# A change to a kernel

A Trainium2 kernel in raw Bass. Each change is traced through the code before it is run; then its result is given, and at the end why.

## The inputs

The reference program's inputs, by name, type and shape:

~~~text
r_dense_x: float32 [2048, 128]
ids: int32 [2048, 26]
tbl_0: float32 [1250, 128]
tbl_1: float32 [125000, 128]
tbl_2: float32 [1000, 128]
tbl_3: float32 [1000, 128]
tbl_4: float32 [12500, 128]
tbl_5: float32 [1250, 128]
tbl_6: float32 [12500, 128]
tbl_7: float32 [12500, 128]
tbl_8: float32 [1250, 128]
tbl_9: float32 [1250, 128]
tbl_10: float32 [12500, 128]
tbl_11: float32 [12500, 128]
tbl_12: float32 [1250, 128]
tbl_13: float32 [12500, 128]
tbl_14: float32 [1000, 128]
tbl_15: float32 [1000, 128]
tbl_16: float32 [12500, 128]
tbl_17: float32 [1000, 128]
tbl_18: float32 [12500, 128]
tbl_19: float32 [1250, 128]
tbl_20: float32 [1250, 128]
tbl_21: float32 [1250, 128]
tbl_22: float32 [1000, 128]
tbl_23: float32 [1000, 128]
tbl_24: float32 [1250, 128]
tbl_25: float32 [1000, 128]
W_top1: float32 [479, 512]
b_top1: float32 [512]
W_top2: float32 [512, 256]
b_top2: float32 [256]
W_top3: float32 [256, 1]
~~~

## The kernel

This version passes the check below.

~~~python
from contextlib import ExitStack
import numpy as np
import concourse.bass as bass
from concourse import mybir
F32 = mybir.dt.float32
F32R = mybir.dt.float32r
I32 = mybir.dt.int32
ALU = mybir.AluOpType
ACT = mybir.ActivationFunctionType
P = 128
D = 128
TABLES = 26
F = TABLES + 1
HID1, HID2 = 512, 256
HALF = 2 * P
TILES, HALVES = 16, 8
VROWS, SPRAYED = 125, 112
CHUNKS = [8] * 8 + [10]
KEPT = len(CHUNKS)
ALWAYS = KEPT - 1
LOOKED_UP_LAST = (1, 2, 4)
CHUNK_AT = [sum(CHUNKS[:n]) for n in range(KEPT + 1)]
UNIT = 2
HOTS = 10
IDS = 3
IDS_ROWS = 32
PAIRS = ALWAYS // 2
LAST = PAIRS
PAIR = [range(2 * p, min(2 * p + 2, KEPT)) for p in range(PAIRS + 1)]
WHOLE_FIRST = 4
SPLIT_AT = {n: i for i, n in enumerate([*range(WHOLE_FIRST, ALWAYS), *range(WHOLE_FIRST), ALWAYS])}
SIZES = sorted(set(CHUNKS))
ROW_NO_AT = {n: sum(SIZES[:i]) for i, n in enumerate(SIZES)}
GATHERED = TABLES - ALWAYS
GROUP_SIZES = (4, 4, 4, 4, 2)
TURNS = len(GROUP_SIZES)
GROUPS = [range(sum(GROUP_SIZES[:n]), sum(GROUP_SIZES[:n + 1])) for n in range(TURNS)]
ROWS = 14
FEATS = 2
FPAD = 32
FOUR = 3 * FPAD + F
BATCH = 8
BATCHES = 4
WIDTH = 3
RECTS = [(3, 5), (6, 8), (9, 11), (12, 14), (15, 18), (18, 20), (21, 24), (24, 26), (1, 2)]
RECT_AT = [sum(x[1] for x in RECTS[:n]) for n in range(len(RECTS))]
LAST_BY_SP, LAST_BY_ACT, LAST_BY_POOL = (0, 1, 2), (3, 4, 8), (5, 6, 7)
ZP_CHUNKS = 4
PACK = 16 * len(RECTS)
OUTS = 7
def pairs_in(h):
    return PAIRS + (h in LOOKED_UP_LAST)
def group_of(t, n):
    group = GROUPS[n]
    return range(group.start, group.stop - (n == TURNS - 1 and t // 2 in LOOKED_UP_LAST))
GATHERS = [(t, n, f) for t in range(TILES) for n in range(TURNS) for f in group_of(t, n)]
GATHER_AT = {(t, f): i for i, (t, n, f) in enumerate(GATHERS)}
def feat_turns():
    order = [("ids", 0, n) for n in range(PAIRS)]
    for n in range(PAIRS):
        order += [("pair", 0, n), ("tile", 0, n)]
    order += [("tile", 0, PAIRS), ("ids", 1, 0), ("ids", 1, 1)]
    for t in range(1, TILES):
        h = t // 2
        if t % 2 == 0:
            order += [("tile", t, 0), ("pair", h, 2), ("tile", t, 1), ("ids", h + 1, 0), ("tile", t, 2),
                      ("ids", h + 1, 1), ("pair", h, 3), ("tile", t, 3), ("pair", h, LAST), ("tile", t, 4)]
        elif h + 1 < HALVES:
            order += [("tile", t, 0), ("tile", t, 1), ("ids", h + 1, 2), ("tile", t, 2), ("pair", h + 1, 0),
                      ("tile", t, 3), ("ids", h + 1, 3), ("pair", h + 1, 1), ("tile", t, 4), ("ids", h + 1, LAST)]
        else:
            order += [("tile", t, n) for n in range(TURNS)]
    return {x: n for n, x in enumerate(x for x in order if x[0] == "tile" or x[1] < HALVES and x[2] < pairs_in(x[1]))}
FEAT_AT = feat_turns()
def ids_before(h):
    return sum(pairs_in(i) for i in range(h))
def units_before(h, n):
    return (sum(CHUNK_AT[PAIR[pairs_in(i) - 1].stop] for i in range(h)) + CHUNK_AT[n]) // UNIT
def row_at(t, f):
    return GATHER_AT[t, f] % ROWS
def turns_before(t, f):
    at = GATHER_AT[t, f] - ROWS
    return 0 if at < 0 else TURNS * GATHERS[at][0] + GATHERS[at][1] + 1
def landed(t, n):
    return 16 * sum(len(group_of(i, n)) for i in range(t % 2, t + 1, 2))
def bass_dlrm_tower(nc, dense_t, ids_gathered, ids_kept, gathered, kept, w1, b1, w2, b2, w3, out):
    with ExitStack() as ctx:
        def sb(name, shape, dt=F32):
            return ctx.enter_context(nc.sbuf_tensor(name, shape, dt))
        def lo(name, shape):
            at = (nc.sbuf_base + 31) // 32 * 32
            part = ctx.enter_context(nc.sbuf_tensor(name, shape, F32R, align_bytes=32))
            return part, nc.alloc_sbuf_tensor_at(f"{name}_before", shape, F32, offset=at)
        def pb(name, shape):
            return ctx.enter_context(nc.psum_tensor(name, shape, F32))
        def sem(name):
            return ctx.enter_context(nc.semaphore(name))
        ident, ident_r = sb("ident", [P, P]), sb("ident_r", [P, PAIRS + 1], F32R)
        row_int, row_no = sb("row_int", [P, sum(SIZES)], I32), sb("row_no", [P, sum(SIZES)])
        table_hi = sb("table_hi", [VROWS, CHUNK_AT[KEPT], D], F32R)
        table_lo, table = lo("table_lo", [VROWS, CHUNK_AT[KEPT], D])
        ids_now = sb("ids_now", [P, TILES, GATHERED], I32)
        rows = sb("rows", [P, ROWS, D])
        at = (nc.sbuf_base + 31) // 32 * 32
        ids_few_no = ctx.enter_context(nc.sbuf_tensor("ids_few_no", [P, 2, HALF], F32R, align_bytes=32))
        ids_few = nc.alloc_sbuf_tensor_at("ids_few", [IDS_ROWS, 2, HALF], I32, offset=at)
        ids_all = sb("ids_all", [P, IDS, 2, HALF])
        hot = sb("hot", [P, HOTS, UNIT, HALF], F32R)
        dense = sb("dense", [P, HALF])
        feat = [sb(f"feat{i}", [P, P * FPAD]) for i in range(FEATS)]
        stage = sb("stage", [P, KEPT, P])
        z = sb("z", [P, TABLES, P])
        zp_hi = sb("zp_hi", [P, ZP_CHUNKS, HALF], F32R)
        zp_lo, zp = zip(*[lo(f"zp_lo{i}", [P, ZP_CHUNKS, HALF]) for i in range(2)])
        w1_hi = sb("w1_hi", [P, ZP_CHUNKS, HID1], F32R)
        w1_lo, w1_sb = lo("w1_lo", [P, ZP_CHUNKS, HID1])
        w2_hi = sb("w2_hi", [P, HID1 // P, HID2], F32R)
        w2_lo, w2_sb = lo("w2_lo", [P, HID1 // P, HID2])
        w3_sb = sb("w3_sb", [P, HID2 // P])
        b1_sb = sb("b1_sb", [P, HID1 // P])
        b2_sb = sb("b2_sb", [P, HID2 // P])
        hid1_hi = sb("hid1_hi", [P, HID1 // P, HALF], F32R)
        hid1_lo, hid1 = lo("hid1_lo", [P, HID1 // P, HALF])
        hid2 = sb("hid2", [P, HID2 // P, HALF])
        y = hid2[0:1, 0, :]
        ps_feat = [pb(f"ps_feat{i}", [P, 512]) for i in range(2)]
        ps_gram = [pb(f"ps_gram{i}", [P, BATCH, P]) for i in range(2)]
        ps_mlp = [pb(f"ps_mlp{i}", [P, 512]) for i in range(2)]
        constants_set = sem("constants_set")
        ident_ready = sem("ident_ready")
        row_no_ready = sem("row_no_ready")
        pads_ready = sem("pads_ready")
        weights_landed = sem("weights_landed")
        biases_landed = sem("biases_landed")
        weights_hi, weights_split = sem("weights_hi"), sem("weights_split")
        table_landed = [sem(f"table_landed{n}") for n in range(KEPT)]
        hi_ready, lo_ready = sem("hi_ready"), sem("lo_ready")
        ids_landed = sem("ids_landed")
        rows_landed = [[sem(f"rows_landed{i}_{n}") for n in range(TURNS)] for i in range(2)]
        ids_few_landed, ids_few_ready = sem("ids_few_landed"), sem("ids_few_ready")
        ids_spread = sem("ids_spread")
        dense_landed, dense_put = sem("dense_landed"), sem("dense_put")
        hot_built, hot_free = sem("hot_built"), sem("hot_free")
        turned, emptied = sem("turned"), sem("emptied")
        unstaged = sem("unstaged")
        gram_done = sem("gram_done")
        z_by_act, z_by_dve = sem("z_by_act"), sem("z_by_dve")
        packed = [sem(f"packed{i}") for i in range(4)]
        packed_by_pool = sem("packed_by_pool")
        packed_dense = [sem(f"packed_dense{i}") for i in range(2)]
        zp_hi_ready, zp_lo_ready = sem("zp_hi_ready"), sem("zp_lo_ready")
        hid1_hi_ready, hid1_lo_ready = sem("hid1_hi_ready"), sem("hid1_lo_ready")
        mlp_done, mlp_copied = sem("mlp_done"), sem("mlp_copied")
        y_written = sem("y_written")
        last_gram = ps_gram[0][:].rearrange("p (i a) b -> p i (a b)", i=2)
        block = ctx.enter_context(nc.Block())
        def mlp_bank(at):
            n = at - OUTS * (HALVES - 1)
            return ps_feat[n] if n in (0, 1) else last_gram[:, n - 2, :] if n in (2, 3) else ps_mlp[at % 2]
        def slots(p):
            return (GATHERED - 1, GATHERED) if p == LAST else (GATHERED + PAIR[p].start, GATHERED + PAIR[p].stop)
        def feature(t, first, stop):
            return feat[t % FEATS][:].rearrange("d (c j f) -> d f j c", j=4, f=FPAD)[:, first:stop, :, :]
        def by_group(x):
            return x.rearrange("d f (j c) -> d f j c", j=4)
        def load_table(eng, n):
            x = kept[n].rearrange("(p c) d -> p (c d)", c=CHUNKS[n])
            for rows_of in (slice(0, SPRAYED), slice(SPRAYED, VROWS)):
                eng.dma_start(table[rows_of, CHUNK_AT[n]:CHUNK_AT[n + 1], :].rearrange("p c d -> p (c d)"),
                              x[rows_of, :]).then_inc(table_landed[n], 16)
        def pack_rects(eng, t, rects, done=None):
            h, q = t // 2, 32 * (t % 4)
            eng.wait_ge(z_by_act, BATCHES * (t + 1))
            eng.wait_ge(z_by_dve, BATCHES * (t + 1))
            for i in rects:
                (g, height), at = RECTS[i], RECT_AT[i]
                eng.dma_start(zp[h % 2][at:at + height, 0:WIDTH, P * (t % 2):P * (t % 2 + 1)],
                              z[q:q + height, g - 1:g - 1 + WIDTH, :]).then_inc(done or packed[t % 4], 16)
        @block.sync
        def _(sp):
            def load_ids(h):
                if h > 0:
                    sp.wait_ge(ids_spread, ids_before(h))
                sp.dma_start(ids_few[:], ids_kept[:, h * HALF:(h + 1) * HALF].rearrange("(p k) s -> p k s", k=2)
                             ).then_inc(ids_few_landed, 16)
            def load_dense(h):
                if h > 0:
                    sp.wait_ge(dense_put, 2 * h)
                sp.dma_start(dense[:], dense_t[:, h * HALF:(h + 1) * HALF]).then_inc(dense_landed, 16)
            def pack(t):
                h = t // 2
                if t % 2 == 0:
                    if h >= 2:
                        sp.wait_ge(mlp_done, OUTS * (h - 2) + HID1 // P)
                    sp.dma_start(zp[h % 2][:, ZP_CHUNKS - 1, :], dense_t[:, h * HALF:(h + 1) * HALF]
                                 ).then_inc(packed_dense[h % 2], 16)
                pack_rects(sp, t, range(len(RECTS)) if t < TILES - 1 else LAST_BY_SP)
            load_ids(0)
            for n in range(ALWAYS):
                load_table(sp, n)
            load_dense(0)
            sp.dma_start(w1_sb[:], w1).then_inc(weights_landed, 16)
            sp.dma_start(w2_sb[:], w2.rearrange("(k p) m -> p k m", p=P)).then_inc(weights_landed, 16)
            sp.dma_start(w3_sb[:], w3).then_inc(biases_landed, 16)
            sp.dma_start(b1_sb[:], b1).then_inc(biases_landed, 16)
            sp.dma_start(b2_sb[:], b2).then_inc(biases_landed, 16)
            load_ids(1)
            load_dense(1)
            load_table(sp, ALWAYS)
            for t in range(2, TILES + 2):
                h = t // 2
                more = h + 1 < HALVES
                if t % 2 == 0 and more:
                    load_ids(h + 1)
                pack(t - 2)
                if t % 2 == 1 and more:
                    load_dense(h + 1)
        @block.gpsimd
        def _(pool):
            for n in SIZES:
                nc.gpsimd.iota(row_int[:, ROW_NO_AT[n]:ROW_NO_AT[n] + n], [[1, n]], base=0, channel_multiplier=n
                               ).then_inc(row_no_ready, 1)
            pool.wait_ge(constants_set, 1)
            nc.gpsimd.affine_select(out=ident[:], in_=ident[:], compare_op=ALU.not_equal, fill=1.0, base=0,
                                    pattern=[[-1, P]], channel_multiplier=1).then_inc(ident_ready, 1)
            pool.wait_ge(ids_landed, 16)
            for t in range(TILES):
                for n in range(TURNS):
                    group = group_of(t, n)
                    if turns_before(t, group[-1]) > 0:
                        pool.wait_ge(turned, turns_before(t, group[-1]))
                    for f in group:
                        nc.gpsimd.indirect_dma_start(
                            rows[:, row_at(t, f), :], None, gathered[f],
                            bass.IndirectOffsetOnAxis(ap=ids_now[:, t, f:f + 1], axis=0),
                        ).then_inc(rows_landed[t % 2][n], 16)
            pack_rects(pool, TILES - 1, LAST_BY_POOL, packed_by_pool)
        @block.tensor
        def _(pe):
            def bank_free(at):
                if at >= 2:
                    pe.wait_ge(emptied, at - 1)
            def turn(t, n):
                at = FEAT_AT["tile", t, n]
                pe.wait_ge(rows_landed[t % 2][n], landed(t, n))
                bank_free(at)
                for k, f in enumerate(group_of(t, n)):
                    mm = nc.tensor.transpose(ps_feat[at % 2][:, k * P:(k + 1) * P], rows[:, row_at(t, f), :], ident[:])
                mm.then_inc(turned, 1)
            def spread_ids(h, p):
                if h >= HALVES or p >= pairs_in(h):
                    return
                at = FEAT_AT["ids", h, p]
                if p == 0:
                    pe.wait_ge(ids_few_ready, h + 1)
                bank_free(at)
                n = len(PAIR[p])
                nc.tensor.matmul(ps_feat[at % 2][:, 0:HALF * n], ident_r[:, p:p + 1].broadcast_to([P, P]),
                                 ids_few_no[:, 0:n, :].rearrange("p k s -> p (k s)"), start=True, stop=True
                                 ).then_inc(ids_spread, 1)
            def look_up(h, p):
                if h >= HALVES or p >= pairs_in(h):
                    return
                at = FEAT_AT["pair", h, p]
                bank_free(at)
                for k, n in enumerate(PAIR[p]):
                    result = ps_feat[at % 2][:, k * HALF:(k + 1) * HALF]
                    whole = h == 0 and n < WHOLE_FIRST
                    if whole:
                        pe.wait_ge(table_landed[n], 16 * 2)
                    elif h <= 1 or p == LAST:
                        pe.wait_ge(lo_ready, SPLIT_AT[n] + 1)
                    for i in range(CHUNKS[n] // UNIT):
                        u = units_before(h, n) + i
                        pe.wait_ge(hot_built, u + 1)
                        for c in range(UNIT):
                            ch = UNIT * i + c
                            first, last = ch == 0, ch == CHUNKS[n] - 1
                            columns = hot[0:VROWS, u % HOTS, c, :]
                            if whole:
                                mm = nc.tensor.matmul(result, table[:, CHUNK_AT[n] + ch, :], columns.bitcast(F32),
                                                      start=first, stop=last)
                            else:
                                nc.tensor.matmul(result, table_hi[:, CHUNK_AT[n] + ch, :], columns,
                                                 start=first, stop=False)
                                mm = nc.tensor.matmul(result, table_lo[:, CHUNK_AT[n] + ch, :], columns,
                                                      start=False, stop=last)
                        mm.then_inc(hot_free, 1)
            def products(t, b):
                x = feat[t % FEATS]
                if b == 0:
                    pe.wait_ge(emptied, max(FEAT_AT["tile", t, TURNS - 1], FEAT_AT["pair", t // 2, pairs_in(t // 2) - 1]) + 1)
                    pe.wait_ge(dense_put, t + 1)
                    if t % 2 == 1:
                        pe.wait_ge(unstaged, t // 2 + 1)
                    if t < FEATS:
                        pe.wait_ge(pads_ready, FEATS)
                at = BATCHES * t + b
                if at >= 2:
                    pe.wait_ge(z_by_act, at - 1)
                    pe.wait_ge(z_by_dve, at - 1)
                for c in range(BATCH):
                    four = x[:, P * (BATCH * b + c):P * (BATCH * b + c + 1)]
                    mm = nc.tensor.matmul(ps_gram[at % 2][0:FOUR, c, 0:4 * F], four[:, 0:FOUR],
                                          four.rearrange("d (j f) -> d j f", f=FPAD)[:, :, 0:F], start=True, stop=True)
                mm.then_inc(gram_done, 1)
            def split_matmuls(at, w_hi, w_lo, x_hi, x_lo, n):
                if at >= 2:
                    pe.wait_ge(mlp_copied, at - 1)
                for c in range(ZP_CHUNKS):
                    for k, (w, x) in enumerate([(w_hi, x_hi), (w_hi, x_lo), (w_lo, x_hi)]):
                        mm = nc.tensor.matmul(ps_mlp[at % 2][:, 0:HALF], w[:, c, n * P:(n + 1) * P], x[:, c, :],
                                              start=(c == 0 and k == 0), stop=(c == ZP_CHUNKS - 1 and k == 2))
                mm.then_inc(mlp_done, 1)
            def three(at, w_hi, w_lo, x_hi, x_lo, n, c, first, last):
                for k, (w, x) in enumerate([(w_hi, x_hi), (w_hi, x_lo), (w_lo, x_hi)]):
                    mm = nc.tensor.matmul(mlp_bank(at)[:, 0:HALF], w[:, c, n * P:(n + 1) * P], x[:, c, :],
                                          start=(first and k == 0), stop=(last and k == 2))
                return mm
            def last_layer1_dense():
                h = HALVES - 1
                pe.wait_ge(zp_lo_ready, h + 1)
                pe.wait_ge(emptied, len(FEAT_AT))
                for n in range(HID1 // P):
                    if n == 2:
                        pe.wait_ge(z_by_act, BATCHES * TILES - 1)
                        pe.wait_ge(z_by_dve, BATCHES * TILES - 1)
                    three(OUTS * h + n, w1_hi, w1_lo, zp_hi, zp_lo[h % 2], n, ZP_CHUNKS - 1, True, False)
            def last_layer1():
                h = HALVES - 1
                pe.wait_ge(zp_hi_ready, h + 3)
                for n in range(HID1 // P):
                    result, columns = mlp_bank(OUTS * h + n)[:, 0:HALF], slice(n * P, (n + 1) * P)
                    for c in range(ZP_CHUNKS - 1):
                        for w in (w1_hi, w1_lo):
                            nc.tensor.matmul(result, w[:, c, columns], zp_hi[:, c, :], start=False, stop=False)
                    if n == 0:
                        pe.wait_ge(zp_lo_ready, h + 3)
                    for c in range(ZP_CHUNKS - 1):
                        mm = nc.tensor.matmul(result, w1_hi[:, c, columns], zp_lo[h % 2][:, c, :],
                                              start=False, stop=c == ZP_CHUNKS - 2)
                    mm.then_inc(mlp_done, 1)
            def last_layer2():
                h = HALVES - 1
                at = OUTS * h + HID1 // P
                for c in range(HID1 // P):
                    pe.wait_ge(hid1_lo_ready, HID1 // P * h + c + 1)
                    if c == 0:
                        pe.wait_ge(mlp_copied, OUTS * h)
                    for n in range(HID2 // P):
                        mm = three(at + n, w2_hi, w2_lo, hid1_hi, hid1_lo, n, c, c == 0, c == HID1 // P - 1)
                        if c == HID1 // P - 1:
                            mm.then_inc(mlp_done, 1)
            def layer1(h, n):
                if h < 0:
                    return
                if n == 0:
                    pe.wait_ge(zp_lo_ready, h + 1)
                    if h == 0:
                        pe.wait_ge(weights_split, 1)
                split_matmuls(OUTS * h + n, w1_hi, w1_lo, zp_hi, zp_lo[h % 2], n)
            def layer2(h, n):
                if h < 0:
                    return
                if n == 0:
                    pe.wait_ge(hid1_lo_ready, HID1 // P * (h + 1))
                    if h == 0:
                        pe.wait_ge(weights_split, 2)
                split_matmuls(OUTS * h + HID1 // P + n, w2_hi, w2_lo, hid1_hi, hid1_lo, n)
            def layer3(h):
                if h < 0:
                    return
                if h == 0:
                    pe.wait_ge(biases_landed, 16 * 3)
                at = OUTS * h + OUTS - 1
                pe.wait_ge(mlp_copied, at)
                for c in range(HID2 // P):
                    mm = nc.tensor.matmul(mlp_bank(at)[0:1, 0:HALF], w3_sb[:, c:c + 1], hid2[:, c, :],
                                          start=(c == 0), stop=(c == HID2 // P - 1))
                mm.then_inc(mlp_done, 1)
            def even(t):
                h = t // 2
                products(t - 1, 0)
                turn(t, 0)
                products(t - 1, 1)
                look_up(h, 2)
                turn(t, 1)
                products(t - 1, 2)
                spread_ids(h + 1, 0)
                turn(t, 2)
                products(t - 1, 3)
                spread_ids(h + 1, 1)
                look_up(h, 3)
                turn(t, 3)
                look_up(h, LAST)
                layer2(h - 2, 0)
                turn(t, 4)
                layer2(h - 2, 1)
            def odd(t):
                h = t // 2
                products(t - 1, 0)
                turn(t, 0)
                products(t - 1, 1)
                layer3(h - 2)
                products(t - 1, 2)
                turn(t, 1)
                spread_ids(h + 1, 2)
                products(t - 1, 3)
                layer1(h - 1, 0)
                turn(t, 2)
                look_up(h + 1, 0)
                layer1(h - 1, 1)
                turn(t, 3)
                spread_ids(h + 1, 3)
                layer1(h - 1, 2)
                look_up(h + 1, 1)
                turn(t, 4)
                layer1(h - 1, 3)
                spread_ids(h + 1, LAST)
            def last_odd(t):
                h = t // 2
                products(t - 1, 0)
                turn(t, 0)
                products(t - 1, 1)
                layer3(h - 2)
                products(t - 1, 2)
                turn(t, 1)
                products(t - 1, 3)
                layer1(h - 1, 0)
                turn(t, 2)
                for n in range(1, HID1 // P):
                    layer1(h - 1, n)
                turn(t, 3)
                turn(t, 4)
            pe.wait_ge(ident_ready, 2)
            for p in range(PAIRS):
                spread_ids(0, p)
            for n in range(PAIRS):
                look_up(0, n)
                turn(0, n)
            turn(0, PAIRS)
            spread_ids(1, 0)
            spread_ids(1, 1)
            odd(1)
            for t in range(2, TILES - 2, 2):
                even(t)
                odd(t + 1)
            even(TILES - 2)
            last_odd(TILES - 1)
            for b in range(BATCHES):
                products(TILES - 1, b)
            last_layer1_dense()
            layer2(HALVES - 2, 0)
            layer2(HALVES - 2, 1)
            layer3(HALVES - 2)
            last_layer1()
            last_layer2()
            layer3(HALVES - 1)
        def copy_products(eng, copy, js, done, t, b):
            at = BATCHES * t + b
            eng.wait_ge(gram_done, at + 1)
            if t >= 4 and b == 0:
                eng.wait_ge(packed[t % 4], PACK * (t // 4))
            q = 32 * (t % 4)
            for j in js:
                op = copy(z[q:q + F, :, 32 * j + BATCH * b:32 * j + BATCH * (b + 1)],
                          ps_gram[at % 2][32 * j:32 * j + F, :, F * j + 1:F * (j + 1)].rearrange("p c g -> p g c"))
            op.then_inc(done, 1)
        @block.scalar
        def _(act):
            copy = nc.scalar.copy
            def empty_turn(t, n):
                at = FEAT_AT["tile", t, n]
                act.wait_ge(turned, TURNS * t + n + 1)
                if t >= FEATS and n == 0:
                    act.wait_ge(gram_done, BATCHES * (t - FEATS + 1))
                group = group_of(t, n)
                copy(feature(t, group.start, group.stop),
                     by_group(ps_feat[at % 2][:, 0:P * len(group)].rearrange("d (f s) -> d f s", s=P))
                     ).then_inc(emptied, 1)
            def empty_pair(h, p):
                if h >= HALVES or p >= pairs_in(h):
                    return
                at = FEAT_AT["pair", h, p]
                first, stop = slots(p)
                act.wait_ge(hot_free, units_before(h, PAIR[p].stop))
                found = ps_feat[at % 2][:, 0:HALF * len(PAIR[p])].rearrange("d (f s) -> d f s", s=HALF)
                if p == 0 and h >= 1:
                    act.wait_ge(gram_done, BATCHES * (2 * h - 1))
                copy(feature(2 * h, first, stop), by_group(found[:, :, 0:P]))
                if p == 0 and h >= 1:
                    act.wait_ge(unstaged, h)
                copy(stage[:, first - GATHERED + 1:stop - GATHERED + 1, :], found[:, :, P:HALF]).then_inc(emptied, 1)
            def number_ids(h):
                if h >= HALVES:
                    return
                if h == 0:
                    act.wait_ge(constants_set, 3)
                act.wait_ge(ids_few_landed, 16 * (h + 1))
                copy(ids_few_no[0:IDS_ROWS, :, :], ids_few[:]).then_inc(ids_few_ready, 1)
            def empty_ids(h, p):
                if h >= HALVES or p >= pairs_in(h):
                    return
                at, no = FEAT_AT["ids", h, p], ids_before(h) + p
                act.wait_ge(ids_spread, no + 1)
                if no >= IDS:
                    of, old = next((i, no - IDS - ids_before(i)) for i in (h, h - 1) if no - IDS >= ids_before(i))
                    act.wait_ge(hot_built, units_before(of, PAIR[old].stop))
                n = len(PAIR[p])
                copy(ids_all[:, no % IDS, 0:n, :].rearrange("p k s -> p (k s)"), ps_feat[at % 2][:, 0:HALF * n]
                     ).then_inc(emptied, 1)
            def unstage(t):
                pairs = pairs_in(t // 2)
                act.wait_ge(emptied, FEAT_AT["pair", t // 2, pairs - 1] + 1)
                if t >= FEATS:
                    act.wait_ge(gram_done, BATCHES * (t - FEATS + 1))
                first = GATHERED - (pairs > PAIRS)
                copy(feature(t, first, TABLES), by_group(stage[:, first - GATHERED + 1:KEPT, :])).then_inc(unstaged, 1)
            def take(t, b):
                copy_products(act, copy, (2, 3), z_by_act, t, b)
            def zp_packed(t):
                by_pool = 16 * len(LAST_BY_POOL) if t == TILES - 1 else 0
                act.wait_ge(packed[t % 4], PACK * (t // 4 + 1) - by_pool)
                if by_pool > 0:
                    act.wait_ge(packed_by_pool, by_pool)
            def split_zp(h, chunks=slice(0, ZP_CHUNKS), samples=slice(0, HALF)):
                copy(zp_hi[:, chunks, samples], zp[h % 2][:, chunks, samples]).then_inc(zp_hi_ready, 1)
            def split_half(h):
                if h < 0:
                    return
                if h >= 1:
                    act.wait_ge(mlp_done, OUTS * (h - 1) + HID1 // P)
                zp_packed(2 * h)
                zp_packed(2 * h + 1)
                act.wait_ge(packed_dense[h % 2], 16 * (h // 2 + 1))
                split_zp(h)
            def result1(h, n):
                if h < 0:
                    return
                at = OUTS * h + n
                if n == 0 and h == 0:
                    act.wait_ge(biases_landed, 16 * 3)
                act.wait_ge(mlp_done, at + 1)
                nc.scalar.activation(hid1[:, n, :], mlp_bank(at)[:, 0:HALF], ACT.Relu,
                                     bias=b1_sb[:, n:n + 1]).then_inc(mlp_copied, 1)
                act.wait_ge(mlp_copied, at + 1)
                copy(hid1_hi[:, n, :], hid1[:, n, :]).then_inc(hid1_hi_ready, 1)
            def result2(h, n):
                if h < 0:
                    return
                at = OUTS * h + HID1 // P + n
                act.wait_ge(mlp_done, at + 1)
                if n == 0 and h > 0:
                    act.wait_ge(y_written, 16 * h)
                nc.scalar.activation(hid2[:, n, :], mlp_bank(at)[:, 0:HALF], ACT.Relu,
                                     bias=b2_sb[:, n:n + 1]).then_inc(mlp_copied, 1)
            def store_y(h):
                if h < 0:
                    return
                at = OUTS * h + OUTS - 1
                act.wait_ge(mlp_done, at + 1)
                copy(y, mlp_bank(at)[0:1, 0:HALF]).then_inc(mlp_copied, 1)
                act.wait_ge(mlp_copied, at + 1)
                act.dma_start(out[h * HALF:(h + 1) * HALF, :].rearrange("b o -> o b"), y).then_inc(y_written, 16)
            def even(t):
                h = t // 2
                take(t - 1, 0)
                empty_turn(t, 0)
                take(t - 1, 1)
                number_ids(h + 1)
                empty_pair(h, 2)
                empty_turn(t, 1)
                take(t - 1, 2)
                empty_ids(h + 1, 0)
                empty_turn(t, 2)
                take(t - 1, 3)
                empty_ids(h + 1, 1)
                empty_pair(h, 3)
                empty_turn(t, 3)
                empty_pair(h, LAST)
                result2(h - 2, 0)
                empty_turn(t, 4)
                result2(h - 2, 1)
            def odd(t):
                h = t // 2
                take(t - 1, 0)
                empty_turn(t, 0)
                take(t - 1, 1)
                store_y(h - 2)
                split_half(h - 1)
                take(t - 1, 2)
                empty_turn(t, 1)
                empty_ids(h + 1, 2)
                take(t - 1, 3)
                unstage(t)
                result1(h - 1, 0)
                empty_turn(t, 2)
                empty_pair(h + 1, 0)
                result1(h - 1, 1)
                empty_turn(t, 3)
                empty_ids(h + 1, 3)
                result1(h - 1, 2)
                empty_pair(h + 1, 1)
                empty_turn(t, 4)
                result1(h - 1, 3)
                empty_ids(h + 1, LAST)
            def last_odd(t):
                h = t // 2
                take(t - 1, 0)
                empty_turn(t, 0)
                take(t - 1, 1)
                store_y(h - 2)
                split_half(h - 1)
                take(t - 1, 2)
                empty_turn(t, 1)
                take(t - 1, 3)
                unstage(t)
                result1(h - 1, 0)
                empty_turn(t, 2)
                for n in range(1, HID1 // P):
                    result1(h - 1, n)
                empty_turn(t, 3)
                empty_turn(t, 4)
            def split_table(n):
                act.wait_ge(table_landed[n], 16 * 2)
                chunks = slice(CHUNK_AT[n], CHUNK_AT[n + 1])
                copy(table_hi[:, chunks, :], table[:, chunks, :]).then_inc(hi_ready, 1)
            act.dma_start(ids_now[:].rearrange("p t f -> p (t f)"), ids_gathered).then_inc(ids_landed, 16)
            act.wait_ge(row_no_ready, len(SIZES))
            copy(row_no[:], row_int[:]).then_inc(row_no_ready, 1)
            number_ids(0)
            for p in range(PAIRS):
                empty_ids(0, p)
            empty_pair(0, 0)
            empty_turn(0, 0)
            for n in (4, 5, 6):
                split_table(n)
            empty_pair(0, 1)
            empty_turn(0, 1)
            for n in (7, 0, 1):
                split_table(n)
            empty_pair(0, 2)
            empty_turn(0, 2)
            number_ids(1)
            for n in (2, 3):
                split_table(n)
            empty_pair(0, 3)
            empty_turn(0, 3)
            empty_turn(0, 4)
            empty_ids(1, 0)
            empty_ids(1, 1)
            odd(1)
            split_table(ALWAYS)
            act.wait_ge(weights_landed, 16 * 2)
            copy(w1_hi[:], w1_sb[:]).then_inc(weights_hi, 1)
            for t in range(2, TILES - 2, 2):
                even(t)
                odd(t + 1)
                if t == 2:
                    copy(w2_hi[:], w2_sb[:]).then_inc(weights_hi, 1)
            even(TILES - 2)
            last_odd(TILES - 1)
            h = HALVES - 1
            act.wait_ge(packed_dense[h % 2], 16 * (h // 2 + 1))
            split_zp(h, slice(ZP_CHUNKS - 1, ZP_CHUNKS))
            for b in range(BATCHES):
                take(TILES - 1, b)
            pack_rects(act, TILES - 1, LAST_BY_ACT)
            zp_packed(TILES - 2)
            split_zp(h, slice(0, ZP_CHUNKS - 1), slice(0, P))
            zp_packed(TILES - 1)
            split_zp(h, slice(0, ZP_CHUNKS - 1), slice(P, HALF))
            store_y(h - 1)
            for n in range(HID1 // P):
                result1(h, n)
            result2(h, 0)
            result2(h, 1)
            store_y(h)
            act.wait_ge(y_written, 16 * HALVES)
        @block.vector
        def _(dve):
            copy = nc.vector.tensor_copy
            def rest(lo, x, hi):
                return nc.vector.tensor_tensor(lo, x, hi.bitcast(F32), ALU.subtract)
            def build(h, p):
                if h >= HALVES or p >= pairs_in(h):
                    return
                dve.wait_ge(emptied, FEAT_AT["ids", h, p] + 1)
                ids = ids_all[:, (ids_before(h) + p) % IDS, :, :]
                for k, n in enumerate(PAIR[p]):
                    no = ROW_NO_AT[CHUNKS[n]]
                    for i in range(CHUNKS[n] // UNIT):
                        u = units_before(h, n) + i
                        if u >= HOTS:
                            dve.wait_ge(hot_free, u - HOTS + 1)
                        for c in range(UNIT):
                            op = nc.vector.tensor_scalar(hot[0:VROWS, u % HOTS, c, :], ids[0:VROWS, k, :],
                                                         row_no[0:VROWS, no + UNIT * i + c:no + UNIT * i + c + 1], None,
                                                         ALU.is_equal)
                        op.then_inc(hot_built, 1)
            def put_dense(t):
                dve.wait_ge(dense_landed, 16 * (t // 2 + 1))
                if t >= FEATS:
                    dve.wait_ge(gram_done, BATCHES * (t - FEATS + 1))
                copy(feature(t, TABLES, F)[:, 0, :, :],
                     dense[:, P * (t % 2):P * (t % 2 + 1)].rearrange("d (j c) -> d j c", j=4)).then_inc(dense_put, 1)
            def take(t, b):
                copy_products(dve, copy, (0, 1), z_by_dve, t, b)
            def rest_zp(h, part=0, chunks=slice(0, ZP_CHUNKS), samples=slice(0, HALF)):
                if h < 0:
                    return
                dve.wait_ge(zp_hi_ready, h + part + 1)
                rest(zp_lo[h % 2][:, chunks, samples], zp[h % 2][:, chunks, samples], zp_hi[:, chunks, samples]
                     ).then_inc(zp_lo_ready, 1)
            def rest_hid1(h, n):
                if h < 0:
                    return
                dve.wait_ge(hid1_hi_ready, HID1 // P * h + n + 1)
                rest(hid1_lo[:, n, :], hid1[:, n, :], hid1_hi[:, n, :]).then_inc(hid1_lo_ready, 1)
            def even(t):
                h = t // 2
                take(t - 1, 0)
                rest_hid1(h - 2, 3)
                take(t - 1, 1)
                build(h, 3)
                take(t - 1, 2)
                put_dense(t)
                build(h, LAST)
                take(t - 1, 3)
                build(h + 1, 0)
            def odd(t):
                h = t // 2
                take(t - 1, 0)
                take(t - 1, 1)
                rest_zp(h - 1)
                take(t - 1, 2)
                put_dense(t)
                take(t - 1, 3)
                build(h + 1, 1)
                rest_hid1(h - 1, 0)
                rest_hid1(h - 1, 1)
                build(h + 1, 2)
                rest_hid1(h - 1, 2)
            def last_odd(t):
                h = t // 2
                take(t - 1, 0)
                take(t - 1, 1)
                rest_zp(h - 1)
                take(t - 1, 2)
                put_dense(t)
                take(t - 1, 3)
                for n in range(HID1 // P):
                    rest_hid1(h - 1, n)
            def split_table(n):
                dve.wait_ge(hi_ready, SPLIT_AT[n] + 1)
                if n < WHOLE_FIRST:
                    dve.wait_ge(hot_free, units_before(0, n + 1))
                chunks = slice(CHUNK_AT[n], CHUNK_AT[n + 1])
                rest(table_lo[:, chunks, :], table[:, chunks, :], table_hi[:, chunks, :]).then_inc(lo_ready, 1)
            nc.vector.memset(ident[:], 0.0).then_inc(constants_set, 1)
            nc.vector.memset(ids_few_no[32:64].bitcast(F32), 0.0).then_inc(constants_set, 1)
            nc.vector.memset(ids_few_no[64:P].bitcast(F32), 0.0).then_inc(constants_set, 1)
            for i in range(FEATS):
                nc.vector.memset(feat[i][:].rearrange("d (s f) -> d s f", f=FPAD)[:, :, F:FPAD], 0.0
                                 ).then_inc(pads_ready, 1)
            dve.wait_ge(ident_ready, 1)
            copy(ident_r[:], ident[:, 0:PAIRS + 1]).then_inc(ident_ready, 1)
            dve.wait_ge(row_no_ready, len(SIZES) + 1)
            build(0, 0)
            build(0, 1)
            build(0, 2)
            for n in range(WHOLE_FIRST, ALWAYS):
                split_table(n)
            put_dense(0)
            build(0, 3)
            split_table(0)
            split_table(1)
            take(0, 0)
            split_table(2)
            take(0, 1)
            build(1, 0)
            split_table(3)
            take(0, 2)
            take(0, 3)
            put_dense(1)
            build(1, 1)
            build(1, 2)
            split_table(ALWAYS)
            dve.wait_ge(weights_hi, 1)
            rest(w1_lo[:], w1_sb[:], w1_hi[:]).then_inc(weights_split, 1)
            for t in range(2, TILES - 2, 2):
                even(t)
                odd(t + 1)
                if t == 2:
                    dve.wait_ge(weights_hi, 2)
                    rest(w2_lo[:], w2_sb[:], w2_hi[:]).then_inc(weights_split, 1)
            even(TILES - 2)
            last_odd(TILES - 1)
            h = HALVES - 1
            rest_zp(h, 0, slice(ZP_CHUNKS - 1, ZP_CHUNKS))
            for b in range(BATCHES):
                take(TILES - 1, b)
            for n in range(HID2 // P):
                at = OUTS * (h - 1) + HID1 // P + n
                dve.wait_ge(mlp_done, at + 1)
                if n == 0:
                    dve.wait_ge(y_written, 16 * (h - 1))
                nc.vector.tensor_scalar(hid2[:, n, :], mlp_bank(at)[:, 0:HALF], b2_sb[:, n:n + 1], 0.0, ALU.add, ALU.max
                                        ).then_inc(mlp_copied, 1)
            rest_zp(h, 1, slice(0, ZP_CHUNKS - 1), slice(0, P))
            rest_zp(h, 2, slice(0, ZP_CHUNKS - 1), slice(P, HALF))
            for n in range(HID1 // P):
                rest_hid1(h, n)
def lay_out_w1(w1, order):
    w = np.zeros((P, ZP_CHUNKS, w1.shape[1]), w1.dtype)
    i, j = np.triu_indices(F, k=1)
    row = np.full((F, F), -1)
    row[i, j] = row[j, i] = np.arange(len(i))
    done = set()
    for (first, height), at in zip(RECTS, RECT_AT):
        for c in range(WIDTH):
            g = first + c
            if g in done:
                continue
            done.add(g)
            n = min(g, height)
            w[at:at + n, c] = w1[row[order[:n], order[g]]]
    w[:, ZP_CHUNKS - 1] = w1[len(i):]
    return w
def kernel(**inputs):
    import concourse.bacc as bacc
    from concourse.bass_utils import run_bass_kernel_spmd
    x = {k: np.asarray(v) for k, v in inputs.items()}
    tables = [x[f"tbl_{f}"] for f in range(TABLES)]
    kept = sorted(range(TABLES), key=lambda f: len(tables[f]))[:KEPT]
    gathered = [f for f in range(TABLES) if f not in kept] + kept[ALWAYS:]
    order = np.array(gathered + kept[:ALWAYS] + [TABLES])
    arrays = {"in_dense_t": np.ascontiguousarray(x["r_dense_x"].T)}
    arrays["in_ids_gathered"] = np.ascontiguousarray(
        x["ids"][:, gathered].reshape(TILES, P, GATHERED).transpose(1, 0, 2).reshape(P, TILES * GATHERED))
    arrays["in_ids_kept"] = np.zeros((2 * IDS_ROWS, len(x["ids"])), x["ids"].dtype)
    arrays["in_ids_kept"][:KEPT] = x["ids"][:, kept].T
    for f in range(TABLES):
        arrays[f"in_tbl_{f}"] = tables[f]
    arrays["in_w1"] = lay_out_w1(x["W_top1"], order)
    arrays["in_b1"] = np.ascontiguousarray(x["b_top1"].reshape(-1, P).T)
    arrays["in_w2"] = x["W_top2"]
    arrays["in_b2"] = np.ascontiguousarray(x["b_top2"].reshape(-1, P).T)
    arrays["in_w3"] = np.ascontiguousarray(x["W_top3"].reshape(-1, P).T)
    nc = bacc.Bacc("TRN2", target_bir_lowering=False, num_devices=1)
    aps = {k: nc.dram_tensor(k, a.shape, mybir.dt.from_np(a.dtype), kind="ExternalInput").ap()
           for k, a in arrays.items()}
    out = nc.dram_tensor("out_y", (x["ids"].shape[0], 1), F32, kind="ExternalOutput").ap()
    bass_dlrm_tower(nc, aps["in_dense_t"], aps["in_ids_gathered"], aps["in_ids_kept"],
                    [aps[f"in_tbl_{f}"] for f in gathered], [aps[f"in_tbl_{f}"] for f in kept],
                    aps["in_w1"], aps["in_b1"], aps["in_w2"], aps["in_b2"], aps["in_w3"], out)
    r = run_bass_kernel_spmd(nc, [arrays], core_ids=[0])
    return r.results[0]["out_y"]
~~~

## The check

Each version is built for the chip and then run in the instruction-level simulator with its race detector on. The run must end, and the outputs must be finite and agree with the reference within bounds. A version can fail by a data race, a semaphore race, a deadlock, NaN or inf, wrong values, a read of memory that it has not written, or a refusal by the build. The simulator fills memory that was never written with NaN and refuses most reads of bytes that still belong to an earlier tile. The race detector takes semaphore waits and drains, with what follows from them, as order. Queue order serves between TensorE's matmuls and transposes, except in the row-tile case below; on another engine it does not order a compute instruction's write after an earlier compute instruction's read, whatever the distance. It also counts as data races, when nothing orders them, two engines on one PSUM bank and 32-partition quadrant, reads included; two matmuls from different row tiles of one tiling mode into one bank and quadrant; and two Pool instructions in which different Q7 cores both read or both write the same 16 partitions, the cores being counted from each operand's start partition. A wait on an engine's compute instruction covers its earlier compute instructions. Most reads of SBUF or PSUM bytes last written under another tensor's name are refused, padding included.

## Change 1, to the kernel above

~~~diff
--- before.py
+++ after.py
@@ -48,6 +48,7 @@
 ZP_CHUNKS = 4
 PACK = 16 * len(RECTS)
 OUTS = 7
+FEAT_BANKS = 3
 def pairs_in(h):
     return PAIRS + (h in LOOKED_UP_LAST)
 def group_of(t, n):
@@ -123,9 +124,9 @@
         hid1_lo, hid1 = lo("hid1_lo", [P, HID1 // P, HALF])
         hid2 = sb("hid2", [P, HID2 // P, HALF])
         y = hid2[0:1, 0, :]
-        ps_feat = [pb(f"ps_feat{i}", [P, 512]) for i in range(2)]
+        ps_feat = [pb(f"ps_feat{i}", [P, 512]) for i in range(FEAT_BANKS)]
         ps_gram = [pb(f"ps_gram{i}", [P, BATCH, P]) for i in range(2)]
-        ps_mlp = [pb(f"ps_mlp{i}", [P, 512]) for i in range(2)]
+        ps_mlp = pb("ps_mlp", [P, 512])
         constants_set = sem("constants_set")
         ident_ready = sem("ident_ready")
         row_no_ready = sem("row_no_ready")
@@ -156,7 +157,13 @@
         block = ctx.enter_context(nc.Block())
         def mlp_bank(at):
             n = at - OUTS * (HALVES - 1)
-            return ps_feat[n] if n in (0, 1) else last_gram[:, n - 2, :] if n in (2, 3) else ps_mlp[at % 2]
+            if n in (0, 1):
+                return ps_feat[n]
+            if n in (2, 3):
+                return last_gram[:, n - 2, :]
+            if n in (HID1 // P + 1, HID1 // P + 1 - OUTS):
+                return ps_feat[2]
+            return ps_mlp
         def slots(p):
             return (GATHERED - 1, GATHERED) if p == LAST else (GATHERED + PAIR[p].start, GATHERED + PAIR[p].stop)
         def feature(t, first, stop):
@@ -238,14 +245,14 @@
         @block.tensor
         def _(pe):
             def bank_free(at):
-                if at >= 2:
-                    pe.wait_ge(emptied, at - 1)
+                if at >= FEAT_BANKS:
+                    pe.wait_ge(emptied, at - FEAT_BANKS + 1)
             def turn(t, n):
                 at = FEAT_AT["tile", t, n]
                 pe.wait_ge(rows_landed[t % 2][n], landed(t, n))
                 bank_free(at)
                 for k, f in enumerate(group_of(t, n)):
-                    mm = nc.tensor.transpose(ps_feat[at % 2][:, k * P:(k + 1) * P], rows[:, row_at(t, f), :], ident[:])
+                    mm = nc.tensor.transpose(ps_feat[at % FEAT_BANKS][:, k * P:(k + 1) * P], rows[:, row_at(t, f), :], ident[:])
                 mm.then_inc(turned, 1)
             def spread_ids(h, p):
                 if h >= HALVES or p >= pairs_in(h):
@@ -255,7 +262,7 @@
                     pe.wait_ge(ids_few_ready, h + 1)
                 bank_free(at)
                 n = len(PAIR[p])
-                nc.tensor.matmul(ps_feat[at % 2][:, 0:HALF * n], ident_r[:, p:p + 1].broadcast_to([P, P]),
+                nc.tensor.matmul(ps_feat[at % FEAT_BANKS][:, 0:HALF * n], ident_r[:, p:p + 1].broadcast_to([P, P]),
                                  ids_few_no[:, 0:n, :].rearrange("p k s -> p (k s)"), start=True, stop=True
                                  ).then_inc(ids_spread, 1)
             def look_up(h, p):
@@ -264,7 +271,7 @@
                 at = FEAT_AT["pair", h, p]
                 bank_free(at)
                 for k, n in enumerate(PAIR[p]):
-                    result = ps_feat[at % 2][:, k * HALF:(k + 1) * HALF]
+                    result = ps_feat[at % FEAT_BANKS][:, k * HALF:(k + 1) * HALF]
                     whole = h == 0 and n < WHOLE_FIRST
                     if whole:
                         pe.wait_ge(table_landed[n], 16 * 2)
@@ -305,11 +312,12 @@
                                           four.rearrange("d (j f) -> d j f", f=FPAD)[:, :, 0:F], start=True, stop=True)
                 mm.then_inc(gram_done, 1)
             def split_matmuls(at, w_hi, w_lo, x_hi, x_lo, n):
-                if at >= 2:
-                    pe.wait_ge(mlp_copied, at - 1)
+                own = at == OUTS * (HALVES - 1) - 2
+                if at >= 1:
+                    pe.wait_ge(mlp_copied, at - own)
                 for c in range(ZP_CHUNKS):
                     for k, (w, x) in enumerate([(w_hi, x_hi), (w_hi, x_lo), (w_lo, x_hi)]):
-                        mm = nc.tensor.matmul(ps_mlp[at % 2][:, 0:HALF], w[:, c, n * P:(n + 1) * P], x[:, c, :],
+                        mm = nc.tensor.matmul(mlp_bank(at)[:, 0:HALF], w[:, c, n * P:(n + 1) * P], x[:, c, :],
                                               start=(c == 0 and k == 0), stop=(c == ZP_CHUNKS - 1 and k == 2))
                 mm.then_inc(mlp_done, 1)
             def three(at, w_hi, w_lo, x_hi, x_lo, n, c, first, last):
@@ -395,10 +403,10 @@
                 look_up(h, LAST)
                 layer2(h - 2, 0)
                 turn(t, 4)
+            def odd(t):
+                h = t // 2
+                products(t - 1, 0)
                 layer2(h - 2, 1)
-            def odd(t):
-                h = t // 2
-                products(t - 1, 0)
                 turn(t, 0)
                 products(t - 1, 1)
                 layer3(h - 2)
@@ -420,6 +428,7 @@
             def last_odd(t):
                 h = t // 2
                 products(t - 1, 0)
+                layer2(h - 2, 1)
                 turn(t, 0)
                 products(t - 1, 1)
                 layer3(h - 2)
@@ -476,7 +485,7 @@
                     act.wait_ge(gram_done, BATCHES * (t - FEATS + 1))
                 group = group_of(t, n)
                 copy(feature(t, group.start, group.stop),
-                     by_group(ps_feat[at % 2][:, 0:P * len(group)].rearrange("d (f s) -> d f s", s=P))
+                     by_group(ps_feat[at % FEAT_BANKS][:, 0:P * len(group)].rearrange("d (f s) -> d f s", s=P))
                      ).then_inc(emptied, 1)
             def empty_pair(h, p):
                 if h >= HALVES or p >= pairs_in(h):
@@ -484,7 +493,7 @@
                 at = FEAT_AT["pair", h, p]
                 first, stop = slots(p)
                 act.wait_ge(hot_free, units_before(h, PAIR[p].stop))
-                found = ps_feat[at % 2][:, 0:HALF * len(PAIR[p])].rearrange("d (f s) -> d f s", s=HALF)
+                found = ps_feat[at % FEAT_BANKS][:, 0:HALF * len(PAIR[p])].rearrange("d (f s) -> d f s", s=HALF)
                 if p == 0 and h >= 1:
                     act.wait_ge(gram_done, BATCHES * (2 * h - 1))
                 copy(feature(2 * h, first, stop), by_group(found[:, :, 0:P]))
@@ -507,7 +516,7 @@
                     of, old = next((i, no - IDS - ids_before(i)) for i in (h, h - 1) if no - IDS >= ids_before(i))
                     act.wait_ge(hot_built, units_before(of, PAIR[old].stop))
                 n = len(PAIR[p])
-                copy(ids_all[:, no % IDS, 0:n, :].rearrange("p k s -> p (k s)"), ps_feat[at % 2][:, 0:HALF * n]
+                copy(ids_all[:, no % IDS, 0:n, :].rearrange("p k s -> p (k s)"), ps_feat[at % FEAT_BANKS][:, 0:HALF * n]
                      ).then_inc(emptied, 1)
             def unstage(t):
                 pairs = pairs_in(t // 2)
@@ -580,10 +589,10 @@
                 empty_pair(h, LAST)
                 result2(h - 2, 0)
                 empty_turn(t, 4)
+            def odd(t):
+                h = t // 2
+                take(t - 1, 0)
                 result2(h - 2, 1)
-            def odd(t):
-                h = t // 2
-                take(t - 1, 0)
                 empty_turn(t, 0)
                 take(t - 1, 1)
                 store_y(h - 2)
@@ -607,6 +616,7 @@
             def last_odd(t):
                 h = t // 2
                 take(t - 1, 0)
+                result2(h - 2, 1)
                 empty_turn(t, 0)
                 take(t - 1, 1)
                 store_y(h - 2)
~~~

### Trace

1. The diff, hunk by hunk.
- `FEAT_BANKS = 3` is added.
- `ps_feat` grows from two tensors to three, and `ps_mlp` shrinks from a list of two to one tensor.
- `mlp_bank` sends n = 0, 1 to `ps_feat[n]`, n = 2, 3 to `last_gram`, n = 5 and -2 to `ps_feat[2]`, and the rest to `ps_mlp`.
- `bank_free` waits on `emptied` at distance 3. The PE writers (`turn`, `spread_ids`, `look_up`) and the ACT readers (`empty_turn`, `empty_pair`, `empty_ids`) index with `% FEAT_BANKS`.
- `split_matmuls` waits for `mlp_copied >= at - own`, with `own` true only at at = 47, and writes `mlp_bank(at)`.
- On PE, `layer2(h - 2, 1)` moves from the end of `even` to just after `products(t - 1, 0)` in `odd` and `last_odd`. On ACT, `result2(h - 2, 1)` moves likewise, after `take(t - 1, 0)`.

2. PSUM space. `ps_feat` takes 3 x 2048 B and each `ps_gram` 8 x 128 x 4 = 4096 B, so two take 8192 B. `ps_mlp` takes 2048 B. The sum is 16384 B, exactly the 16 KiB per partition (8 banks) that the Trainium skill gives on its PSUM page. In declaration order: banks 0-2, 3-4, 5-6, 7. Each `c` slice of a gram starts 512 B apart, so an output of 108 floats stays in one bank, and `last_gram` splits bank 3 from bank 4.

3. Can PE overwrite a feature bank that ACT still reads? For at = 3, `pe.wait_ge(emptied, 1)`: turn 0, the last user of bank 0, is emptied. For at = 50 the wait is 48, so turns 0 to 47 are emptied, and 47 % 3 = 50 % 3 = 2. This needs increments in `FEAT_AT` order. In `even` the list is tile 0, pair 2, tile 1, ids 0, tile 2, ids 1, pair 3, tile 3, pair LAST, tile 4, and ACT empties in that order. In `odd`: tile 0, tile 1, ids 2, tile 2, pair 0, tile 3, ids 3, pair 1, tile 4, ids LAST, again as ACT does. All increments come from ACT, so the count identifies the turn. PE and ACT use one index and one modulus.

4. Did the shorter lead protect some other buffer? PE may now run one turn further ahead.
- `rows`: Pool refills only after `turned`, which the transposes themselves raise.
- `hot`: reuse needs `hot_free`; use needs `hot_built`.
- `ids_few_no`: `number_ids(h + 1)` overwrites it in `even`, but ACT has by then run every `empty_ids(h, p)`, each behind `ids_spread`. For h = 0, `number_ids(1)` follows the four `empty_ids(0, p)`.
- `feat`: PE reads it in `products`, whose b == 0 branch names the last tile and last pair in `emptied`, plus `dense_put` and `unstaged`.
- `table_lo` over `table`: DVE waits on `hot_free` for the whole-table look-ups.
None of these rests on the distance in `bank_free`.

5. One MLP bank: does PE write it too early? At at = 1, `mlp_copied >= 1` means output 0 has been read by the activation carrying that increment. At at = 20 (half 2, layer 3), `layer3` waits for 20. At at = 21, `split_matmuls` waits for 21, which includes `store_y(2)`. In every ordinary case all earlier outputs have been read before `ps_mlp` is written.

6. Does the tighter wait close a cycle? In `odd`, PE runs layer1 n = 0, turn 2, look_up 0, layer1 n = 1, turn 3, spread 3, layer1 n = 2, look_up 1, turn 4, layer1 n = 3. ACT runs result1 0, empty_turn 2, empty_pair 0, result1 1, empty_turn 3, empty_ids 3, result1 2, empty_pair 1, empty_turn 4, result1 3. Each layer1 n needs result1 n - 1, which sits earlier on ACT and needs only PE work issued earlier. layer1 n = 0 needs `store_y(h - 2)`, which ACT runs before `split_half`. `last_odd` has the same pairing.

7. The moved half of layer 2. Take t = 4: PE issues `layer2(0, 0)` (at 4), turn(4, 4); then in odd(5) products(4, 0), `layer2(0, 1)` (at 5, wait 5), turn(5, 0). ACT runs result2(0, 0), empty_turn(4, 4), take(4, 0), result2(0, 1), empty_turn(5, 0). Output 4 is copied before PE needs count 5. `layer3(0)` then waits 6, met by result2(0, 1). Odd(1) and odd(3) have h - 2 < 0 and return. Even(14) and last_odd(15) give layer2(5, 0) and layer2(5, 1), so no half is lost or doubled.

8. Does the later read of `hid1_hi`/`hid1_lo` meet the next half's writer? `result1(h - 1, 0)` waits `mlp_done` for an output issued after `layer2(h - 2, 1)`, and only then writes; `rest_hid1(h - 1, 0)` waits on `hid1_hi_ready` from that ACT copy. The later `hid2[:, 1, :]` write precedes layer3 through `mlp_copied`. Column 0, which `y` shares, still waits for `y_written` in result2 n = 0.

9. The ending, where banks are mixed. `last_layer1_dense` waits for every `emptied`, then opens 49 and 50 in `ps_feat[0]` and `ps_feat[1]`. Outputs 51 and 52 go to gram 0 once the z counters reach 63; product 62 was its last user and product 63 uses gram 1. Output 46 goes to `ps_mlp` after `mlp_copied >= 46`. Output 47 goes to `ps_feat[2]` with wait 46, so output 46 may still be unread, but that is another bank, and all `ps_feat` turns are emptied. No later start=True falls in banks 0, 1 or gram 0 before `last_layer1` accumulates, so the written bits survive.

10. DVE reads 46 and 47 behind `mlp_done` 47 and 48. `layer3(6)` at 48 waits for both copies before writing `ps_mlp`. `last_layer2` waits for `mlp_copied >= 49`, so `ps_feat[2]` (47) and `ps_mlp` (48) are free; 53 and 54 then accumulate in those two separate banks. ACT reading 53 while PE writes 54 is therefore no conflict. Layer 3 at 55 returns to `ps_mlp` after count 55. As for two incrementers of `mlp_copied`: count 46 can come from ACT alone, since DVE's first increment needs output 46, issued after that wait.

11. No fault was found. The riskiest new access is output 47 in `ps_feat[2]` under the looser wait; `pe.wait_ge(emptied, len(FEAT_AT))` closes it in front, and `pe.wait_ge(mlp_copied, OUTS * h)` behind it. The forecast is that the run ends with correct values.

Verdict before the run: it passes the check (chance of passing: 93 in 100).

### Result

The version passed the check. It also gave the right result on a Trainium2 chip.

## Why change 1 passed

A near version failed with a data race:

~~~text
PsumBankConflict: PSUM bank conflict (core 0): PE WRITE(ps_mlp) and the earlier Activation READ(ps_mlp) both use PSUM bank 7, partitions 0-31, and nothing orders them: the earlier instruction is Activation instruction #90 and engine PE is only synchronized with Activation instructions through #85.
Prior Instruction I-4653 : ACT Activation wait:S[mlp_done]>=1 out=[dt.float32@hid1_lo_before_55_set:[[1024, 128], [1, 256]]] in=[dt.float32@ps_mlp_set:[[512, 128], [1, 256]], dt.float32@b1_sb_set:[[4, 128], [1, 1]], 1, 0] func=ActivationFunctionType.Relu  update:S[mlp_copied]++1
[cut]
~~~

From that version to this one (the hunks that bear on the fault; 4 others are left out):

~~~diff
--- before.py
+++ after.py
@@ -127,5 +127,5 @@
         ps_feat = [pb(f"ps_feat{i}", [P, 512]) for i in range(FEAT_BANKS)]
         ps_gram = [pb(f"ps_gram{i}", [P, BATCH, P]) for i in range(2)]
-        ps_mlp = pb("ps_mlp", [P, 2, HALF])
+        ps_mlp = pb("ps_mlp", [P, 512])
         constants_set = sem("constants_set")
         ident_ready = sem("ident_ready")
@@ -162,7 +162,7 @@
             if n in (2, 3):
                 return last_gram[:, n - 2, :]
-            if n == HID1 // P + 1:
+            if n in (HID1 // P + 1, HID1 // P + 1 - OUTS):
                 return ps_feat[2]
-            return ps_mlp[:, at % 2, :]
+            return ps_mlp
         def slots(p):
             return (GATHERED - 1, GATHERED) if p == LAST else (GATHERED + PAIR[p].start, GATHERED + PAIR[p].stop)
@@ -313,6 +313,7 @@
                 mm.then_inc(gram_done, 1)
             def split_matmuls(at, w_hi, w_lo, x_hi, x_lo, n):
-                if at >= 2:
-                    pe.wait_ge(mlp_copied, at - 1)
+                own = at == OUTS * (HALVES - 1) - 2
+                if at >= 1:
+                    pe.wait_ge(mlp_copied, at - own)
                 for c in range(ZP_CHUNKS):
                     for k, (w, x) in enumerate([(w_hi, x_hi), (w_hi, x_lo), (w_lo, x_hi)]):
~~~

The easiest place to break is the change from two MLP banks to one. Layer-1 output 1 goes into the bank from which ACT still reads output 0. The line that holds it is `pe.wait_ge(mlp_copied, at - own)` under `if at >= 1`. At at = 1 it waits for 1, the increment on the Relu that reads output 0.

The near version put two 1024-byte halves in one 2 KiB bank, `ps_mlp[:, at % 2, :]`, yet kept `if at >= 2` and `at - 1`. Output 1 then had no wait at all. The message names ACT's read of `ps_mlp` with `mlp_done>=1`, which is output 0. The PE write is likely output 1's matmul; the message does not print it. Disjoint halves do not help. The PSUM page and the check both count two engines by bank and 32-partition quadrant, not by address.

In the kernel before the change, `ps_mlp[at % 2]` named two whole banks, which made `at - 1` enough.

The one looser wait left in `split_matmuls` is at = 47, where `own` gives 46. Output 47 lies in `ps_feat[2]`, so output 46 in `ps_mlp` may still be unread. All feature turns are emptied by then through `pe.wait_ge(emptied, len(FEAT_AT))`.

The trace in hindsight. The forecast was right. Step 5 decided it: it tests at = 1 and finds the wait for 1, which is the order missing in the near version. Steps 9 and 10 close the exception at 47 and the shared banks of outputs 53 and 54. The recounts agree: 16384 B of PSUM; wait 48 at feature turn 50; own only at 47; output 54 in `ps_feat[2]`, output 55 in `ps_mlp`. The result settles the doubts about a cycle in step 6 and about the moved layer-2 half in steps 7 and 8. Step 11 calls output 47 the riskiest access; the near run broke at the ordinary reuse that step 5 had closed. No step rests on left-out lines.

To carry over. When a change puts two alternating PSUM buffers into one bank and 32-partition quadrant, recount each reuse wait per bank and quadrant: where another engine copies each output behind a wait for that output alone, the writer must wait for the copy of the output just before it, even where the columns are disjoint. Where one output keeps a looser wait, check that it has a bank of its own.
